# A change to a kernel

A Trainium2 kernel in Tile for eight cores. Each change is traced through the code before it is run; then its result is given, and at the end why.

## The inputs

From the reference program:

~~~python
kernel_name = 'mk_prb_d2_jaxref_r8_509bee'
~~~

The reference program's inputs, by name, type and shape, before any split over the cores:

~~~text
L0_attn_encodings: bfloat16 [32, 256, 128]
L0_attn_attn_W: bfloat16 [128, 384]
L0_attn_attn_b: bfloat16 [384]
L0_attn_out_W: bfloat16 [128, 128]
L0_attn_out_b: bfloat16 [128]
L0_ffn_Wg: bfloat16 [8, 128]
L0_ffn_W1: bfloat16 [8, 512, 128]
L0_ffn_b1: bfloat16 [8, 512]
L0_ffn_W2: bfloat16 [8, 128, 512]
L0_ffn_b2: bfloat16 [8, 128]
L1_attn_W_qkv: bfloat16 [384, 128]
L1_ffn_shared_up: bfloat16 [512, 128]
L1_ffn_shared_gate: bfloat16 [512, 128]
L1_ffn_shared_down: bfloat16 [128, 512]
L1_ffn_routed_up: bfloat16 [7, 512, 128]
L1_ffn_routed_gate: bfloat16 [7, 512, 128]
L1_ffn_routed_down: bfloat16 [7, 128, 512]
L1_ffn_router_w: bfloat16 [7, 128]
~~~

## The kernel

This version passes the check below. Parts that the changes do not touch are left out, as marked.

~~~python
import concourse.bass as bass
import concourse.tile as tile
from concourse import mybir
from concourse.kernels.custom_comms.mesh import tile_mesh_allgather_device
F32 = mybir.dt.float32
BF = mybir.dt.bfloat16
HF = mybir.dt.float16
I32 = mybir.dt.int32
ALU = mybir.AluOpType
AF = mybir.ActivationFunctionType
AX = mybir.AxisListType
ET = mybir.EngineType
GROUP = [list(range(8))]
def input_shard_spec():
    return {"L0_attn_encodings": (("core_a", "core_b", "hbm"), None, None)}
def kernel(tc, ins, outs):
    nc = tc.nc
    out = outs[0]
    PE, ACT, DVE, POOL, SP = nc.tensor, nc.scalar, nc.vector, nc.gpsimd, nc.sync
    with tc.tile_pool(name="cst", bufs=1) as cst, \
         tc.tile_pool(name="wk", bufs=1) as wk, \
         tc.tile_pool(name="rot", bufs=3) as rot, \
         tc.tile_pool(name="drm", bufs=1, space=bass.MemoryType.DRAM) as drm, \
         tc.tile_pool(name="psA", bufs=2, space=bass.MemoryType.PSUM) as psA, \
         tc.tile_pool(name="psB", bufs=2, space=bass.MemoryType.PSUM) as psB, \
         tc.tile_pool(name="psC", bufs=2, space=bass.MemoryType.PSUM) as psC, \
         tc.manual_schedule(engines={ET.PE, ET.Activation, ET.DVE, ET.Pool}):
        def pm(shape, dt=F32, name="m"):
            return psB.tile(shape, dt, name=name, tag="m")
        def pl(shape, dt=F32, name="s"):
            return psA.tile(shape, dt, name=name, tag="s", bufs=2, offset=0)
        def pa(shape, dt=F32, name="acc"):
            return psC.tile(shape, dt, name=name, tag="acc")
        def sb(shape, dt, name, tag=""):
            return cst.tile(shape, dt, name=name, tag=tag or name)
# ... lines 36 to 77 left out
        wz = sb([128, 512], BF, "wz")
        DVE.memset(wz[:], 0.0)
        wps = []
        def warm(n):
            if not wps:
                wps.append(pa([128, 512], name="wp"))
            wp = wps[0]
            for _ in range(n):
                PE.matmul(wp[:], wz[:, 0:128], wz[:], start=True, stop=True)
# ... lines 87 to 94 left out
        POOL.affine_select(out=idf[:], in_=idf[:], compare_op=ALU.is_equal, fill=0.0, base=0,
                           pattern=[[-1, 128]], channel_multiplier=1)
# ... lines 97 to 101 left out
        POOL.affine_select(out=mkb[:], in_=mkb[:], compare_op=ALU.is_ge, fill=0.0, base=0,
                           pattern=[[-32, 4], [-8, 4]], channel_multiplier=1)
        POOL.affine_select(out=mkb[:], in_=mkb[:], compare_op=ALU.is_ge, fill=0.0, base=7,
                           pattern=[[32, 4], [8, 4]], channel_multiplier=-1)
        POOL.tensor_tensor(mkb[:, 0:2, :], mkb[:, 0:2, :], mkb[:, 2:4, :], ALU.add)
        om = sb([128, 4, 32], BF, "om")
        POOL.memset(om[:], 0.0)
        for j in range(4):
            POOL.memset(om[:, j, 8 * j:8 * j + 8], 1.0)
        Pts = [sb([128, 2, 384], BF, f"Pt{i}") for i in range(6)]
        ident = sb([128, 128], BF, "ident")
        utri = sb([128, 128], HF, "utri")
        iotas = sb([128, 64, 8], HF, "iotas")
        onesq = sb([128, 128], HF, "onesq")
        etie = sb([128, 8], F32, "etie")
        scol = sb([128, 1], F32, "scol")
        nhalf = sb([128, 4], F32, "nhalf")
        def consts2():
            POOL.tensor_copy(ident[:], idf[:])
            POOL.memset(utri[:], 1.0)
            POOL.affine_select(out=utri[:], in_=utri[:], compare_op=ALU.is_gt, fill=0.0, base=0,
# ... lines 123 to 125 left out
            for r in range(2):
                POOL.iota(scol[64 * r:64 * r + 64, :], pattern=[[0, 1]], base=1000, channel_multiplier=1,
                          allow_small_or_imprecise_dtypes=True)
            POOL.memset(onesq[:], 1.0)
            POOL.iota(etie[:], pattern=[[1, 8]], base=0, channel_multiplier=0,
                      allow_small_or_imprecise_dtypes=True)
            POOL.tensor_scalar_mul(etie[:], etie[:], 1.0 / 64.0)
            POOL.memset(nhalf[:], -0.5)
        def vcopy(o, i):
            DVE.tensor_copy(o, i)
        def acopy(o, i):
            ACT.activation(o, i, AF.Copy)
        def ln_stats(src, cs, tag):
            n = len(cs)
            st = wk.tile([128, n, 6], F32, name=tag + "st")
            mv = wk.tile([128, n, 2], F32, name=tag + "mv")
            for i, c in enumerate(cs):
                DVE.bn_stats(out=st[:, i, :], in_=src[:, c, :])
            for i in range(n):
                DVE.bn_aggr(out=mv[:, i, :], in_=st[:, i, :])
            return mv
        def ln_apply(src, dst, cs, mv, rstd):
            for i, c in enumerate(cs):
                DVE.tensor_scalar(dst[:, c, :], src[:, c, :], mv[:, i, 0:1], rstd[:, i:i + 1],
                                  ALU.subtract, ALU.mult)
        class Route:
            def __init__(self, n, ne, tag, eps, gp):
                self.n, self.ne, self.tag, self.eps, self.gp = n, ne, tag, eps, gp
                self.mask = self.t([128, n, 8], "mask", HF)
                if ne < 8:
                    POOL.memset(self.mask[:], 0.0)
            def t(self, shape, name, dt=F32):
                return wk.tile(shape, dt, name=self.tag + name)
            def bc(self, a):
                return a.unsqueeze(2).to_broadcast([128, self.n, self.ne])
            def choose(self, lp):
                n, ne = self.n, self.ne
                lg = lp[:, :, 0:ne]
                m1, d = self.t([128, n], "m1"), self.t([128, n, ne], "d")
                t, m2 = self.t([128, n, ne], "t"), self.t([128, n], "m2")
                self.d = d
                return [
                    lambda: DVE.reduce_max(m1[:], lg, axis=AX.X),
                    lambda: DVE.tensor_tensor(d[:], lg, self.bc(m1[:]), ALU.subtract),
                    lambda: DVE.tensor_scalar(t[:], d[:], 0.0, -1e35, ALU.is_ge, ALU.mult),
                    lambda: DVE.tensor_tensor(t[:], t[:], d[:], ALU.add),
                    lambda: DVE.reduce_max(m2[:], t[:], axis=AX.X),
                    lambda: DVE.tensor_tensor(self.mask[:, :, 0:ne], d[:], self.bc(m2[:]), ALU.is_ge),
                ]
            def scaled(self, rstd):
                self.dr = self.t([128, self.n, self.ne], "dr")
                DVE.tensor_tensor(self.dr[:], self.d[:], self.bc(rstd), ALU.mult)
            def rank(self):
                n = self.n
                mflat = self.mask[:].rearrange("p c e -> p (c e)")
                self.rp = pm([128, 2, n * 8], name="rp")
                PE.matmul(self.rp[:, 0, :], utri[:], mflat, start=True, stop=True)
                PE.matmul(self.rp[:, 1, :], onesq[:], mflat, start=True, stop=True)
            def slots(self):
                n, gp = self.n, self.gp
                mx = self.mx = self.t([128, 8], "mx")
                return [
                    lambda: DVE.scalar_tensor_tensor(gp[:, :, 8:16], self.mask[:], 1000.0,
                                                     self.rp[:, 0, :].rearrange("p (c e) -> p c e", e=8),
                                                     ALU.mult, ALU.add),
                    lambda: DVE.reduce_max(mx[:], self.rp[:, 1, :].rearrange("p (c e) -> p e c", e=8), axis=AX.X),
                ]
            def spill(self):
                n, gp, mx = self.n, self.gp, self.mx
                top = self.t([128, 1], "top")
                hs = self.hs = self.t([128, 8], "hs")
                hb = hs[:].unsqueeze(1).to_broadcast([128, n, 8])
                v, p7 = self.t([128, n, 8], "v"), self.t([128, n], "p7")
                return [
                    lambda: DVE.tensor_tensor(mx[:], mx[:], etie[:], ALU.subtract),
                    lambda: DVE.reduce_max(top[:], mx[:], axis=AX.X),
                    lambda: DVE.tensor_scalar(hs[:], mx[:], top[:], None, ALU.is_ge),
                    lambda: DVE.tensor_tensor(v[:], gp[:, :, 8:16], hb, ALU.mult),
                    lambda: DVE.reduce_sum(p7[:], v[:], axis=AX.X),
                    lambda: DVE.tensor_scalar_add(gp[:, :, 15], p7[:], -64.0),
                ]
            def spill_index(self):
                ei, es = self.t([128, 8], "ei"), self.t([128, 1], "es")
                ex = self.ex = self.t([128, 1], "ex", I32)
                return [
                    lambda: DVE.tensor_tensor(ei[:], self.hs[:], etie[:], ALU.mult),
                    lambda: DVE.reduce_sum(es[:], ei[:], axis=AX.X),
                    lambda: DVE.tensor_scalar_mul(ex[:], es[:], 64.0),
                ]
            def expw(self):
                self.E = self.t([128, self.n, self.ne], "E")
                ACT.activation(self.E[:], self.dr[:], AF.Exp)
            def weights(self):
                n, ne, gp = self.n, self.ne, self.gp
                D, s, r = self.t([128, n, ne], "D"), self.t([128, n], "s"), self.t([128, n], "r")
                ops = [
                    lambda: DVE.tensor_tensor(D[:], self.mask[:, :, 0:ne], self.E[:], ALU.mult),
                    lambda: DVE.reduce_sum(s[:], D[:], axis=AX.X),
                ]
                if self.eps:
                    s2 = self.t([128, n], "s2")
                    ops += [
                        lambda: DVE.reduce_sum(s2[:], self.E[:], axis=AX.X),
                        lambda: DVE.scalar_tensor_tensor(s[:], s2[:], self.eps, s[:], ALU.mult, ALU.add),
                    ]
                ops += [
                    lambda: DVE.reciprocal(r[:], s[:]),
                    lambda: DVE.tensor_tensor(gp[:, :, 0:ne], D[:], self.bc(r[:]), ALU.mult),
                ]
                if ne < 8:
                    v, g7 = self.t([128, n, 7], "v2"), self.t([128, n], "g7")
                    ops += [
                        lambda: DVE.tensor_tensor(v[:], gp[:, :, 0:7],
                                                  self.hs[:, 0:7].unsqueeze(1).to_broadcast([128, n, 7]), ALU.mult),
                        lambda: DVE.reduce_sum(g7[:], v[:], axis=AX.X),
                        lambda: DVE.tensor_copy(gp[:, :, 7], g7[:]),
                    ]
                return ops
        class Dispatch:
            def __init__(self, gp, xn, xgT, PwT, name):
                self.gp, self.xn, self.xgT, self.PwT = gp, xn, xgT, PwT
                self.P, self.g, self.tp = {}, {}, {}
                self.gpT = sb([32, 4, 128], HF, name)
                self.rows_d = drm.tile([2, 32, 2, 128], HF, name=name + "d")
                self.rep = sb([128, 2, 16, 256], HF, name + "r", "reps")
            def build(self, c):
                P = rot.tile([128, 64, 8], HF, name="P", bufs=3)
                self.P[c] = P
                pb = self.gp[:, c, 8:16].unsqueeze(1).to_broadcast([128, 64, 8])
                DVE.tensor_tensor(P[:], iotas[:], pb, ALU.is_equal)
            def gather(self, c):
                gp = pm([128, 512], name="gp")
                self.g[c] = gp
                PE.matmul(gp[:], self.xn[:, c, :], self.P[c][:].rearrange("p s e -> p (s e)"), start=True, stop=True)
            def evac(self, c, eng):
                eng(self.xgT[:, :, c * 64:(c + 1) * 64], self.g[c][:].rearrange("p (s e) -> p e s", e=8))
            def rows(self, h):
                tp = pm([32, 2, 128], HF, name="tpg")
                for i in range(2):
                    b = 2 * h + i
                    PE.transpose(tp[:, i, :], self.gp[:, 2 * b:2 * b + 2, :].rearrange("p c v -> p (c v)"), idh[:])
                self.tp[h] = tp
            def rows_out(self, h):
                DVE.tensor_copy(self.gpT[:, 2 * h:2 * h + 2, :], self.tp[h][:])
            def rows_dma(self, h):
                SP.dma_start(out=self.rows_d[h], in_=self.gpT[:, 2 * h:2 * h + 2, :])
                for r in range(2):
                    src = self.rows_d[h, 16 * r:16 * r + 16].rearrange("v b t -> v (b t)")
                    SP.dma_start(out=self.rep[64 * r:64 * r + 64, h], in_=src.unsqueeze(0).to_broadcast([64, 16, 256]))
            def scatter(self, e, h, eng):
                out = self.PwT[:, e, 2 * h:2 * h + 2, :].rearrange("k b t -> k (b t)")
                if eng is DVE:
                    DVE.scalar_tensor_tensor(out, self.rep[:, h, 8 + e, :], scol[:], self.rep[:, h, e, :],
                                             ALU.is_equal, ALU.mult)
                else:
                    hot = rot.tile([128, 256], HF, name="hot", bufs=1)
                    POOL.tensor_scalar(hot[:], self.rep[:, h, 8 + e, :], scol[:], None, ALU.is_equal)
                    POOL.tensor_tensor(out, hot[:], self.rep[:, h, e, :], ALU.mult)
            def combine(self, o, b, e, y, bo, stop):
                for r in range(2):
                    PE.matmul(o[r][:, bo, :], self.PwT[64 * r:64 * r + 64, e, b, :], y[64 * r:64 * r + 64, :],
                              start=False, stop=stop, skip_group_check=True)
        tasks = {}
        def task(eng, name, dur, fn, deps=(), alloc=(), free=(), at=0.0):
            assert name not in tasks, name
            tasks[name] = dict(eng=eng, dur=dur, fn=fn, deps=list(deps), alloc=list(alloc), free=list(free), at=at,
                               idx=len(tasks), bias=0.0)
        def chain(name, ops, n, deps=(), alloc=(), free=()):
            box = []
            def first():
                box.extend(ops())
                assert len(box) == n
                box[0]()
            for i in range(n):
                task("DVE", name if i == n - 1 else f"{name}.{i}", 0.13, first if i == 0 else (lambda i=i: box[i]()),
                     deps if i == 0 else [f"{name}.{i - 1}"], alloc if i == 0 else (), free if i == n - 1 else ())
        def lat(a, b):
            return 0.2 if a["eng"] != b["eng"] else 0.12 if a["eng"] == "DVE" else 0.0
        def run_tasks():
# ... lines 305 to 313 left out
            def visit(n):
                stack = [(n, 0)]
                while stack:
                    m, i = stack.pop()
                    if i == 0:
                        if m in seen:
                            continue
                        seen.add(m)
                    us = tasks[m]["users"]
                    if i < len(us):
# ... lines 324 to 330 left out
            for n in order:
                t = tasks[n]
                rank[n] = t["dur"] + max([rank[u] + lat(t, tasks[u])
                                          for u in t["users"]], default=0.0)
            freed = {k: [0.0] * v for k, v in slots.items()}
# ... lines 336 to 339 left out
            while left:
                best = {}
                for n in ready:
                    t = tasks[n]
                    e = t["eng"]
                    st = max([t["at"]] + [end[d] + lat(tasks[d], t) for d in t["deps"]])
                    need = {}
                    ok = True
                    for a in t["alloc"]:
                        need[a] = need.get(a, 0) + 1
                    for a, k in need.items():
                        f = sorted(freed[a])
                        if len(f) < k:
                            ok = False
                            break
                        st = max(st, f[k - 1])
                    if not ok:
                        continue
                    st = max(st, eng_t.get(e, 0.0))
                    key = (max(st, eng_t.get(e, 0.0) + 0.1), -rank[n] - t["bias"], t["idx"])
                    if e not in best or key < best[e][0]:
                        best[e] = (key, st, n)
# ... lines 362 to 366 left out
                if t["eng"] == "PE" and 0.5 < st < 36.0 and not started:
                    started = n == "base0"
                    pad = 2 if n == "lg0" else 0
                    warm(0 if started else pad + int((st - eng_t.get("PE", 0.6)) / (0.43 if st < 4.5 else 0.22)))
                fin = st + t["dur"]
                end[n] = fin
                eng_t[t["eng"]] = fin
                for a in t["free"]:
                    freed[a].append(fin + 0.2)
                ready.remove(n)
                del left[n]
# ... lines 378 to 380 left out
                        ready.append(u)
                t["fn"]()
        xn = sb([128, 8, 128], HF, "xn")
        xT = sb([128, 4, 128, 2], HF, "xT")
        xTf = xT[:].rearrange("d b p r -> d (b p r)")
        xsTv = xsT[:, 0, :].rearrange("d (b p r) -> d b p r", p=128, r=2)
        wq = sb([128, 3, 128], BF, "wq")
        qT = sb([128, 1024], HF, "qT", "qT")
        km = [sb([128, 1024], HF, f"km{j}") for j in range(4)]
        bcol = sb([128, 2], F32, "bcol")
        bvb = sb([128, 1], BF, "bvb")
        abp = sb([1, 2, 128], BF, "abp")
        rs0 = sb([128, 8], F32, "rs0")
        wgh = sb([128, 2, 8], HF, "wgh")
        rwT = sb([128, 8], F32, "rwT")
        b1T = sb([128, 32], F32, "b1T")
        wvT = sb([128, 128], BF, "wvT")
        A1 = sb([128, 128], BF, "A1")
        crow = sb([1, 4, 128], BF, "crow")
        aT = sb([128, 4, 128, 2], HF, "aT")
        aTf = aT[:].rearrange("d b p r -> d (b p r)")
        dmax = sb([128, 4], F32, "dmax")
        awr = aw[:].rearrange("k (h t d) -> k t h d", t=3, d=8)
        T = {}
        def cast_w(t):
            POOL.tensor_copy(wq[:, t, :].rearrange("k (h d) -> k h d", d=8), awr[:, t, :, :])
        def cast_b():
            for i, t in enumerate((0, 2)):
                POOL.tensor_copy(abp[:, i, :].rearrange("o (h d) -> o h d", d=8),
                                 ab[:].rearrange("o (h t d) -> o t h d", t=3, d=8)[:, t, :, :])
        def bias_cols():
            T["bp"] = pm([128, 512], name="bp")
            for i in range(2):
                PE.matmul(T["bp"][:, i:i + 1], abp[:, i, :], ones[:, 0:1], start=True, stop=True)
        def bias_out():
            DVE.tensor_copy(bcol[:, 0:2], T["bp"][:, 0:2])
            DVE.tensor_copy(bvb[:], T["bp"][:, 1:2])
        def stats0(b):
            T["mv", b] = ln_stats(x_sb, (2 * b, 2 * b + 1), f"l0{b}")
        def rstd0(b):
            lnv = wk.tile([128, 2], F32, name=f"l0lv{b}")
            ACT.activation(lnv[:], T["mv", b][:, :, 1], AF.Ln, bias=epsc[:])
            ACT.activation(rs0[:, 2 * b:2 * b + 2], lnv[:], AF.Exp, scale=-0.5)
        def apply0(b):
            ln_apply(x_sb, xn, (2 * b, 2 * b + 1), T["mv", b], rs0[:, 2 * b:2 * b + 2])
        def xT0(b):
            T["xT", b] = pm([128, 2, 128], HF, name="tp")
            for i in range(2):
                PE.transpose(T["xT", b][:, i, :], xn[:, 2 * b + i, :], idh[:])
        def xT0o(b, evac):
            evac(xT[:, b, :, :].rearrange("d p r -> d r p"), T["xT", b][:])
        def qk0(b):
            sl = slice(b * 256, (b + 1) * 256)
            T["qk", b] = pm([128, 2, 256], name="qk")
            PE.matmul(T["qk", b][:, 0, :], wq[:, 1, :], xTf[:, sl], start=True, stop=True)
            PE.matmul(T["qk", b][:, 1, :], wq[:, 0, :], xTf[:, sl], start=True, stop=True)
        def q0o(b):
            sl = slice(b * 256, (b + 1) * 256)
            if b == 0:
                ACT.activation(qT[:, sl], T["qk", b][:, 1, :], AF.Identity, bias=bcol[:, 0:1])
            else:
                DVE.tensor_scalar_add(qT[:, sl], T["qk", b][:, 1, :], bcol[:, 0:1])
        def km0o(b, js):
            sl = slice(b * 256, (b + 1) * 256)
            for j in js:
                DVE.tensor_scalar_mul(km[j][:, sl], T["qk", b][:, 0, :], mk[:, j:j + 1])
        def km0s(b):
            sl = slice(b * 256, (b + 1) * 256)
            for j in range(4):
                DVE.tensor_scalar_mul(km[j][:, sl], T["kT", b][:], mk[:, j:j + 1])
        def k0o(b):
            T["kT", b] = rot.tile([128, 256], HF, name="kT", bufs=1)
            vcopy(T["kT", b][:], T["qk", b][:, 0, :])
        def v0(b):
            vp = T["v", b] = pm([128, 2, 128], name="vp")
            for i in range(2):
                c = b * 2 + i
                PE.matmul(vp[:, i, :], xTf[:, c * 128:(c + 1) * 128], wq[:, 2, :], start=True, stop=True)
        def v0o(b):
            vv = T["v", b][:].rearrange("p c (i j d) -> p c i j d", j=4, d=8)
            for j in range(4):
                DVE.tensor_copy(vm[:, j, b * 2:b * 2 + 2, :, 8 * j:8 * j + 8], vv[:, :, :, j, :])
        units = [(b, j, g2) for b in range(4) for j in range(4) for g2 in range(2)]
        ops = {}
        def qk(u):
            b, j, g2 = units[u]
            q0 = b * 256
            S = T["S", u] = pl([128, 2, 512], name="S")
            for gi in range(2):
                rs = slice(32 * (g2 * 2 + gi), 32 * (g2 * 2 + gi) + 32)
                PE.matmul(S[:, gi, 0:128], km[j][rs, q0 + 128:q0 + 256], qT[rs, q0 + 128:q0 + 256],
                          start=True, stop=True)
            for gi in range(2):
                rs = slice(32 * (g2 * 2 + gi), 32 * (g2 * 2 + gi) + 32)
                PE.matmul(S[:, gi, 128:384], km[j][rs, q0:q0 + 128], qT[rs, q0:q0 + 256],
                          start=True, stop=True)
        def expS(u):
            ACT.activation(Pts[u % 6][:], T["S", u][:, :, 0:384], AF.Exp, scale=8.0 ** -0.5)
        def mask(u):
            dg = Pts[u % 6][:, :, 0:256].rearrange("p g (b k) -> p g b k", k=128)
            POOL.affine_select(out=dg, in_=dg, compare_op=ALU.is_ge, fill=0.0, base=0,
                               pattern=[[0, 2], [0, 2], [1, 128]], channel_multiplier=-1)
        def pv(t):
            b, j, _ = units[2 * t]
            if b not in ops:
                ops[b] = pa([128, 2, 256], name="op")
            op = ops[b]
            for blk in range(2):
                for w in range(2):
                    for i in range(4):
                        Pt = Pts[(2 * t + i // 2) % 6][:, i % 2, :]
                        lhsT = vm[:, j, 2 * b + blk, i, :] if w == 0 else om[:, j, :]
                        o = op[32 * i:32 * i + 32, w, 0:256] if blk == 0 else op[32 * i:32 * i + 32, w, 128:256]
                        PE.matmul(o, lhsT, Pt[:, 128:384] if blk == 0 else Pt[:, 0:128],
                                  start=(j == 0 and blk == 0 and w == 0), stop=(j == 3 and blk == 1),
                                  skip_group_check=True, tile_position=(0, 32 * i))
        def att_rec(b):
            lnd = rot.tile([128, 256], F32, name="lnd", bufs=2)
            ACT.activation(lnd[:], ops[b][:, 1, :], AF.Ln)
            rec = rot.tile([128, 256], F32, name="rec", bufs=2)
            ACT.activation(rec[:], lnd[:], AF.Exp, scale=-1.0)
            T["rec", b] = lnd, rec
        def att_out(b):
            lnd, rec = T["rec", b]
            DVE.tensor_tensor(aTf[:, b * 256:(b + 1) * 256], ops[b][:, 0, :], rec[:], ALU.mult)
            junk = rot.tile([128, 256], BF, name="junk", bufs=1)
            DVE.tensor_tensor_reduce(junk[:], lnd[:], lnd[:], 1.0, 0.0, ALU.mult, ALU.max, dmax[:, b:b + 1])
        def centred(w, n, name):
            sm = wk.tile([n, 1], F32, name=name + "sm")
            DVE.reduce_sum(sm[:], w[:], axis=AX.X)
            DVE.tensor_scalar_mul(sm[:], sm[:], -1.0 / 128.0)
            T[name] = wk.tile([n, 128], F32, name=name + "wc")
            DVE.tensor_scalar_add(T[name][:], w[:], sm[:])
        def centredT(n, name):
            T[name + "T"] = pm([128, 8], name="tw")
            PE.transpose(T[name + "T"][:, 0:n], T[name][:], idf[0:n, 0:n])
        def wg_out():
            DVE.tensor_copy(wgh[:, 0, :], T["wgT"][:])
            DVE.tensor_tensor(wgh[:, 1, :], T["wgT"][:], wgh[:, 0, :], ALU.subtract)
        gp0 = sb([128, 8, 16], HF, "gp0")
        r0 = Route(8, 8, "r0", None, gp0)
        d0 = Dispatch(gp0, xn, sb([128, 8, 512], HF, "xg0"), sb([128, 8, 4, 128], HF, "PwT0", "PwT"), "gpT0")
        def logits0():
            T["lp"] = pm([128, 8, 8], name="lp")
            for c in range(8):
                for w in range(2):
                    PE.matmul(T["lp"][:, c, :], xsTv[:, c // 2, :, c % 2], wgh[:, w, :], start=(w == 0), stop=(w == 1))
        def tr_b1():
            T["b1"] = pm([128, 32], BF, name="tw")
            PE.transpose(T["b1"][:], b1n[:], ident[0:32, 0:32])
        def mm_crow():
            T["cr"] = pm([1, 128], name="cr")
            PE.matmul(T["cr"][:], bvb[:], ow[:], start=True, stop=True)
        def crow_out():
            DVE.tensor_tensor(crow[:], T["cr"][:].unsqueeze(1).to_broadcast([1, 4, 128]),
                              ob[:].unsqueeze(1).to_broadcast([1, 4, 128]), ALU.add)
        def tr_wv():
            T["wv"] = pm([128, 128], BF, name="tw")
            PE.transpose(T["wv"][:], wqkv1[:, 2, :], ident[:])
        def mm_A1():
            T["A1"] = pm([128, 128], name="ap_")
            PE.matmul(T["A1"][:], wqkv1[:, 0, :], wqkv1[:, 1, :], start=True, stop=True)
        for n, t in dict(x0=2.2, x1=2.6, aw=2.8, ab=3.0, x2=3.2, x3=3.2, wg=3.6, late=6.0, xst=8.0, w1=10.0, w2=14.0, qkv1=15.0,
                         l1w=30.0).items():
            task("LOAD" + n, n, 0.0, lambda: None, at=t)
        for i, t in enumerate((1, 0, 2)):
            task("POOL", f"wq{t}", 0.25, lambda t=t: cast_w(t), ["aw"])
# ... lines 548 to 550 left out
        task("DVE", "biaso", 0.14, bias_out, ["bias"], free=["m"])
        task("DVE", "mk", 0.07, lambda: DVE.tensor_tensor(mk[:], mkb[:, 0, :], mkb[:, 1, :], ALU.add))
        for b in range(4):
            task("DVE", f"stats{b}", 0.56, lambda b=b: stats0(b), [f"x{b}"])
# ... lines 555 to 571 left out
        for u in range(32):
# ... lines 573 to 575 left out
            task("ACT", f"exp{u}", 0.69, lambda u=u: expS(u), [f"S{u}"] + ([f"pv{(u - 6) // 2}"] if u >= 6 else []) +
                 ([f"exp{u - 1}"] if u else []), free=["s"])
            task("POOL", f"mask{u}", 0.58, lambda u=u: mask(u), [f"exp{u}", "consts2"])
            if u % 2 == 1:
                task("PE", f"pv{t}", 0.55, lambda t=t: pv(t), [f"mask{u - 1}", f"mask{u}", f"vo{b}"] +
                     ([f"pv{t - 1}"] if t else []), ["op"] if t % 4 == 0 else [])
        for b in range(4):
# ... lines 583 to 587 left out
        task("PE", "lg0", 0.7, logits0, ["xst", "wgo"], ["m"])
        chain("choose0", lambda: r0.choose(T["lp"]), 6, ["lg0"], free=["m"])
        task("DVE", "dr0", 0.14, lambda: r0.scaled(rs0[:]), ["choose0"] + [f"rstd{b}" for b in range(4)])
        task("ACT", "expw0", 0.17, r0.expw, ["dr0"])
# ... lines 592 to 613 left out
        NF = 2
# ... lines 615 to 619 left out
        def get_bank():
            if ("bk", 0) not in T:
                for i in range(4):
                    T["bk", i] = psA.tile([128, 512], F32, name=f"bk{i}", tag=f"bk{i}", bufs=1, offset=2048 * i)
                    banks.append(T["bk", i])
            return banks.pop(0)
        def h0(i, t):
            e, b0, nb = items[i]
            n = nb * 128
            if t == 0:
                T["hT", i] = rot.tile([128, 4, 512], HF, name="hT", bufs=4)
            m = 4 // nb
            hp = T["hp", i, t] = get_bank()
            for k in range(m):
                hc = t * m + k
                PE.matmul(hp[:, k * n:k * n + n], w1t[:, 0, e * 512 + hc * 128:e * 512 + hc * 128 + 128],
                          xg0[:, e, b0 * 128:b0 * 128 + n], start=True, stop=True)
        def gelu0(i, t):
            e, b0, nb = items[i]
            n, m = nb * 128, 4 // nb
            for k in range(m):
                hc = t * m + k
                ACT.activation(T["hT", i][:, hc, 0:n], T["hp", i, t][:, k * n:k * n + n], AF.Gelu,
                               bias=b1T[:, e * 4 + hc:e * 4 + hc + 1])
            banks.append(T["hp", i, t])
        def y0(i):
            e, b0, nb = items[i]
            yp = T["yp", i] = pm([128, nb, 128], name="yp")
            for b in range(nb):
                for hc in range(4):
                    PE.matmul(yp[:, b, :], T["hT", i][:, hc, b * 128:(b + 1) * 128], w2t[:, hc, e * 128:(e + 1) * 128],
                              start=(hc == 0), stop=(hc == 3))
        def y0o(i):
            e, b0, nb = items[i]
            if e not in ys:
                ys[e] = sb([128, 4, 128], HF, f"ys0_{e}", f"ys{e}")
            vcopy(ys[e][:, b0:b0 + nb, :], T["yp", i][:])
# ... lines 657 to 669 left out
        def comb0(i):
            e, b0, nb = items[i]
            for b in range(b0, b0 + nb):
                d0.combine(o0, b, e, ys[e][:, b, :], b, e == 7)
# ... lines 674 to 714 left out
        rts = [Route(4, 7, f"r1{h}", 1e-9, gp1[:, 4 * h:4 * h + 4, :]) for h in range(2)]
        hs = [sb([128, 4, 256], BF, f"hs{b}", f"km{b}") for b in range(4)]
        gs, us = gt[:, 0, 3584:4096], ut[:, 0, 3584:4096]
        mine = sb([128, 8, 128], BF, "mine", "xsT")
        every = sb([128, 4, 8, 256], BF, "every")
        ov = out[:, :, :].rearrange("(r b) (p q) d -> p r b (q d)", r=8, q=2)
        def x1_add(h):
            bs = slice(2 * h, 2 * h + 2)
            for r in range(2):
                DVE.tensor_tensor(x1v[:, bs, r, :], o0[r][:, bs, :], xsv[:, bs, r, :], ALU.add)
        def tpf(h):
            t = T["tpf", h] = pm([128, 4, 128], name="tpf")
            for i in range(4):
                PE.transpose(t[:, i, :], x1[:, 4 * h + i, :], idf[:])
        def x1To(h):
            T["x1T", h] = rot.tile([128, 4, 128], F32, name="x1T", bufs=1)
            (acopy if h else vcopy)(T["x1T", h][:], T["tpf", h][:])
        def stats1(h):
            mv = T["mv1", h] = ln_stats(x1, range(4 * h, 4 * h + 4), f"l1{h}")
            ve = T["ve", h] = wk.tile([128, 4], F32, name=f"l1ve{h}")
            DVE.tensor_scalar_add(ve[:], mv[:, :, 1], 1e-5)
        def rstd1(h):
            T["rs1", h] = wk.tile([128, 4], F32, name=f"l1rs{h}")
            POOL.tensor_tensor(T["rs1", h][:], T["ve", h][:], nhalf[:], ALU.pow)
        def nbias1(h):
            T["nb1", h] = wk.tile([128, 4], F32, name=f"l1nb{h}")
            DVE.scalar_tensor_tensor(T["nb1", h][:], T["mv1", h][:, :, 0], -1.0, T["rs1", h][:], ALU.mult, ALU.mult)
        def apply1(h):
            for i in range(4):
                ACT.activation(xm[:, 4 * h + i, :], x1[:, 4 * h + i, :], AF.Identity, bias=T["nb1", h][:, i:i + 1],
                               scale=T["rs1", h][:, i:i + 1])
        def logits1(h):
            lp = T["lp1", h] = pm([128, 4, 8], name="lp1")
            for i in range(4):
                PE.matmul(lp[:, i, 0:7], T["x1T", h][:, i, :], rwT[:, 0:7], start=True, stop=True)
        def xmT(h):
            tp = T["xmT", h] = pm([128, 512], HF, name="tp")
            for i in range(4):
                PE.transpose(tp[:, i * 128:(i + 1) * 128], xm[:, 4 * h + i, :], idh[:])
        def q1(h):
            qp = T["q1", h] = pm([128, 512], name="qp1")
            PE.matmul(qp[:], A1[:], xT1[:, h * 512:(h + 1) * 512], start=True, stop=True)
        def q1_out(h):
            o = qT1[:, h * 512:(h + 1) * 512]
            if h:
                ACT.activation(o, T["q1", h][:], AF.Copy, scale=128.0 ** -0.5)
            else:
                DVE.tensor_scalar_mul(o, T["q1", h][:], 128.0 ** -0.5)
        def vv1(h):
            vp = T["v1", h] = pm([128, 4, 128], name="vp1")
            for i in range(4):
                c = 4 * h + i
                PE.matmul(vp[:, i, :], xT1[:, c * 128:(c + 1) * 128], wvT[:], start=True, stop=True)
        def s1(b):
            S = T["S1", b] = pm([128, 2, 256], name="S1")
            for qb in range(2):
                PE.matmul(S[:, qb, :], qT1[:, b * 256 + qb * 128: b * 256 + qb * 128 + 128],
                          xT1[:, b * 256:(b + 1) * 256], start=True, stop=True)
        def s1m(b):
            nm = T["nm", b] = rot.tile([128, 2], F32, name="nm")
            DVE.tensor_reduce(nm[:], T["S1", b][:], op=ALU.max, axis=AX.X, negate=True)
        def s1o(b):
            mx = rot.tile([128, 2], F32, name="mxs")
            DVE.tensor_reduce(mx[:], T["S1", b][:], op=ALU.max, axis=AX.X)
            Sx = T["Sx", b] = rot.tile([128, 2, 256], F32, name="Sx", bufs=2)
            DVE.tensor_tensor(Sx[:], T["S1", b][:], mx[:].unsqueeze(2).to_broadcast([128, 2, 256]), ALU.subtract)
        def e1(b):
            Pf = rot.tile([128, 2, 256], BF, name="Pf", bufs=2)
            sm = rot.tile([128, 2], F32, name="sm")
            for qb in range(2):
                if b < 2:
                    ACT.activation(Pf[:, qb, :], T["S1", b][:, qb, :], AF.Exp, bias=T["nm", b][:, qb:qb + 1],
                                   accum_out=sm[:, qb:qb + 1])
                else:
                    ACT.activation(Pf[:, qb, :], T["Sx", b][:, qb, :], AF.Exp, accum_out=sm[:, qb:qb + 1])
            T["Pf", b] = Pf, sm
        def p1(b):
            Pf, sm = T["Pf", b]
            rc = rot.tile([128, 2], F32, name="rc")
            DVE.reciprocal(rc[:], sm[:])
            for qb in range(2):
                DVE.tensor_scalar_mul(Pf[:, qb, :], Pf[:, qb, :], rc[:, qb:qb + 1])
        def pT1(b):
            tp = T["pT1", b] = pm([128, 2, 2, 128], BF, name="tps")
            for qb in range(2):
                for kb in range(2):
                    PE.transpose(tp[:, kb, qb, :], T["Pf", b][0][:, qb, kb * 128:(kb + 1) * 128], ident[:])
        def spill_dma(h):
            gx = rot.tile([128, 512], BF, name="gx", bufs=2)
            ux = rot.tile([128, 512], BF, name="ux", bufs=2)
            dx = rot.tile([128, 4, 128], BF, name="dx", bufs=2)
            ereg = SP.value_load(rts[h].ex[0:1, 0:1], min_val=0, max_val=6)
            SP.dma_start(out=gx[:], in_=gt[:, 0, bass.ds(ereg * 512, 512)])
            SP.dma_start(out=ux[:], in_=ut[:, 0, bass.ds(ereg * 512, 512)])
            SP.dma_start(out=dx[:], in_=dt_[:, :, bass.ds(ereg * 128, 128)])
            T["spill", h] = gx, ux, dx
        def set_(k, f):
            T[k] = f()
        sgs.extend(sb([128, 256], BF, f"sg{i}") for i in range(5))
        def hp1(key, g_, u_, rhs, k):
            hp = T["hp1", key] = get_bank()
            for t, w in ((0, g_), (1, u_)):
                PE.matmul(hp[:, t * 256:t * 256 + 256], w[:, k * 128:k * 128 + 128], rhs, start=True, stop=True)
        def silu(key):
            T["sg", key] = sgs.pop(0)
            ACT.activation(T["sg", key][:], T["hp1", key][:, 0:256], AF.Silu)
        def gate(key, dst, k):
            DVE.tensor_tensor(dst[:, k, :], T["sg", key][:], T["hp1", key][:, 256:512], ALU.mult)
            banks.append(T["hp1", key])
            sgs.append(T["sg", key])
        def he1(h, e, k):
            if k == 0:
                T["hT1", h, e] = rot.tile([128, 4, 256], BF, name="hT1", tag="hT", bufs=4)
            g_, u_ = (gt[:, 0, e * 512:(e + 1) * 512], ut[:, 0, e * 512:(e + 1) * 512]) if e < 7 else T["spill", h][:2]
            hp1((h, e, k), g_, u_, d1.xgT[:, e, h * 256:h * 256 + 256], k)
        def y1(h, e):
            if e % 2 == 0:
                T["yp1", h, e // 2] = pm([128, 2, 2, 128], name="yp1")
            yp = T["yp1", h, e // 2]
            for bi in range(2):
                for hc in range(4):
                    PE.matmul(yp[:, e % 2, bi, :], T["hT1", h, e][:, hc, bi * 128:(bi + 1) * 128],
                              dt_[:, hc, e * 128:(e + 1) * 128] if e < 7 else T["spill", h][2][:, hc, :],
                              start=(hc == 0), stop=(hc == 3))
        def y1o(h, p):
            T["Y1", h, p] = sb([128, 2, 2, 128], BF, f"ys1_{p}_{h}", f"ys{p + 4 * h}")
            acopy(T["Y1", h, p][:], T["yp1", h, p][:])
        def o1_base(h):
            T["o1", h] = [pa([128, 2, 128], name="o1") for r in range(2)]
            for r in range(2):
                o = T["o1", h][r]
                first = True
                for bi in range(2):
                    b = h * 2 + bi
                    for kb in range(2):
                        PE.matmul(o[:, bi, :], pT[:, b, kb, r, :], v1[:, 2 * b + kb, :], start=first, stop=False,
                                  skip_group_check=True)
                        first = False
                    for hc in range(4):
                        PE.matmul(o[:, bi, :], hs[b][:, hc, r * 128:(r + 1) * 128],
                                  dt_[:, hc, 896:1024], start=False, stop=False, skip_group_check=True)
        def comb1(b, p):
            h, bi = b // 2, b % 2
            for i in range(2):
                d1.combine(T["o1", h], b, 2 * p + i, T["Y1", h, p][:, i, bi, :], bi, p == 3)
        def finish1(b):
            for r in range(2):
                DVE.tensor_tensor(mine[:, 2 * b + r, :], T["o1", b // 2][r][:, b % 2, :], x1[:, 2 * b + r, :], ALU.add)
        def send1(b):
            tile_mesh_allgather_device(tc, every[:, b], mine[:, 2 * b:2 * b + 2, :].rearrange("p c d -> p (c d)"),
                                       "R p f -> S p R f", replica_groups=GROUP)
            SP.dma_start(out=ov[:, :, b, :], in_=every[:, b])
        SCE, SCD = "POOL", 1.9
        first = [f"h{len(items) - 1}{t}" for t in range(2)]
        EXPB = 2
        last = len(items) - 1
        task("ACT", "ldexp0", 1.3, lambda: ACT.preload_act_table_set("exp_and_others"),
             [f"gelu{i}{t}" for i in range(len(items)) for t in range(items[i][2])])
        task("ACT", "ldsilu0", 1.3, lambda: ACT.preload_act_table_set("silu_and_others"), ["e0", "e1", "expw10"])
        for h in range(2):
            lastc = names[h][-1]
            cs = range(4 * h, 4 * h + 4)
            ev = "DVE" if h == 0 else "ACT"
            task("DVE", f"x1{h}", 0.67, lambda h=h: x1_add(h), [lastc], free=["acc", "acc"] if h == 1 else [])
            task("PE", f"tpf{h}", 0.9, lambda h=h: tpf(h), [f"x1{h}"], ["m"])
            task("ACT" if h else "DVE", f"x1To{h}", 0.6 - 0.12 * h, lambda h=h: x1To(h), [f"tpf{h}"], ["x1T"], free=["m"])
            task("DVE", f"st1{h}", 1.2, lambda h=h: stats1(h), [f"x1{h}"])
            task("POOL", f"rs1{h}", 1.0, lambda h=h: rstd1(h), [f"st1{h}"])
            task("PE", f"lg1{h}", 1.0, lambda h=h: logits1(h), [f"x1To{h}", "rwo"], ["m"], free=["x1T"])
            chain(f"ch1{h}", lambda h=h: rts[h].choose(T["lp1", h]), 6, [f"lg1{h}"], free=["m"])
            task("DVE", f"dr1{h}", 0.12, lambda h=h: rts[h].scaled(T["rs1", h][:]), [f"ch1{h}", f"rs1{h}"])
            task("DVE", f"nb1{h}", 0.07, lambda h=h: nbias1(h), [f"rs1{h}"])
            if h == 0:
                task("DVE", f"ap1{h}", 0.9, lambda: ln_apply(x1, xm, range(4), T["mv1", 0], T["rs1", 0]), [f"nb1{h}"])
            else:
                task("ACT", f"ap1{h}", 1.2, lambda h=h: apply1(h), [f"nb1{h}"])
            task("PE", f"rk1{h}", 0.15, lambda h=h: rts[h].rank(), [f"ch1{h}"], ["m"])
            chain(f"so1{h}", rts[h].slots, 2, [f"rk1{h}"], free=["m"])
            chain(f"sl1{h}", rts[h].spill, 6, [f"so1{h}"])
            task("PE", f"xmT{h}", 0.35, lambda h=h: xmT(h), [f"ap1{h}"], ["m"])
            task("ACT" if h else "DVE", f"xmTo{h}", 0.6 - 0.12 * h, lambda h=h: (acopy if h else vcopy)(xT1[:, h * 512:(h + 1) * 512], T["xmT", h][:]), [f"xmT{h}"], free=["m"])
# ... lines 896 to 899 left out
            for c in cs:
                task("DVE", f"P1{c}", 0.34, lambda c=c: d1.build(c), [f"sl1{h}"], ["P"])
                task("PE", f"g1{c}", 0.3, lambda c=c: d1.gather(c), [f"P1{c}", f"ap1{h}"], ["m"], free=["P"])
                task(ev, f"go1{c}", 0.6, lambda c=c, ev=ev: d1.evac(c, vcopy if ev == "DVE" else acopy), [f"g1{c}"], free=["m"])
            for b in (2 * h, 2 * h + 1):
# ... lines 905 to 912 left out
                task("ACT", f"pTo{b}", 0.48, lambda b=b: acopy(pT[:, b, :, :, :], T["pT1", b][:]), [f"pT{b}"], free=["m"])
            chain(f"ix1{h}", rts[h].spill_index, 3, [f"sl1{h}"])
            task("ACT", f"expw1{h}", 0.15, lambda h=h: rts[h].expw(), [f"dr1{h}", f"ldexp{h}"])
            chain(f"wt1{h}", rts[h].weights, 9, [f"expw1{h}", f"sl1{h}"])
            task("PE", f"rw1{h}", 0.2, lambda h=h: d1.rows(h), [f"wt1{h}"], ["m"])
            task("DVE", f"ro1{h}", 0.2, lambda h=h: d1.rows_out(h), [f"rw1{h}"], free=["m"])
            task("SP", f"gx{h}", 1.0, lambda h=h: spill_dma(h), [f"ix1{h}"])
            task("SP", f"rep1{h}", 6.0, lambda h=h: d1.rows_dma(h), [f"ro1{h}"] + [f"sc0{e}{k}" for e in range(8) for k in range(2)])
            def sg_deps(h, e):
                return ["ldsilu1" if h == 1 or e >= EXPB else "ldsilu0"]
            for b in (2 * h, 2 * h + 1):
                for k in range(4):
# ... lines 925 to 927 left out
                    task("ACT", "sil" + key, 0.27, lambda key=key: silu(key), ["hp" + key] + sg_deps(h, 0), ["sg"])
                    task("DVE", "mul" + key, 0.34, lambda b=b, k=k, key=key: gate(key, hs[b], k), ["sil" + key], free=["b", "sg"])
            for e in range(8):
                for k in range(4):
                    key = f"{h}{e}{k}"
                    task("PE", "hp" + key, 0.28, lambda h=h, e=e, k=k: he1(h, e, k), [f"go1{c}" for c in cs] + ["l1w"] + first +
                         ([f"gx{h}"] if e == 7 else []) + ([f"hp{h}{e}{k - 1}"] if k else []) +
                         ([f"hp{h}{e - 1}3"] if e and not k else []), ["b"] + ([] if k else ["hT"]))
                    task("ACT", "silu" + key, 0.27, lambda h=h, e=e, k=k: silu((h, e, k)), ["hp" + key] + sg_deps(h, e), ["sg"])
                    task("DVE", "mul" + key, 0.34, lambda h=h, e=e, k=k: gate((h, e, k), T["hT1", h, e], k), ["silu" + key],
                         free=["b", "sg"])
                task("PE", f"y1{h}{e}", 0.56, lambda h=h, e=e: y1(h, e), [f"mul{h}{e}{k}" for k in range(4)] +
                     ([f"y1{h}{e - 1}"] if e else []), [] if e % 2 else ["m"], free=["hT"])
                task(SCE, f"sc1{h}{e}", SCD, lambda h=h, e=e: d1.scatter(e, h, POOL if SCE == "POOL" else DVE), [f"rep1{h}", names[1][-1]])
            task("PE", f"base1{h}", 1.7, lambda h=h: o1_base(h), [f"muls{b}{k}" for b in (2 * h, 2 * h + 1) for k in range(4)] +
                 [f"pTo{b}" for b in (2 * h, 2 * h + 1)] + [f"v1o{h}"], ["acc", "acc"])
            for p in range(4):
                task("ACT", f"y1o{h}{p}", 0.48, lambda h=h, p=p: y1o(h, p), [f"y1{h}{2 * p + 1}"], free=["m"])
                dp = [f"y1o{h}{p}", f"base1{h}", f"sc1{h}{2 * p}", f"sc1{h}{2 * p + 1}"]
                if p < 3:
                    task("PE", f"cb1{h}{p}", 0.5, lambda h=h, p=p: [comb1(b, p) for b in (2 * h, 2 * h + 1)], dp)
                else:
                    for b in (2 * h, 2 * h + 1):
                        task("PE", f"cb1l{b}", 0.3, lambda b=b, p=p: comb1(b, p), dp + [f"cb1{h}{q}" for q in range(3)])
            for b in (2 * h, 2 * h + 1):
                task("DVE", f"fin{b}", 0.5, lambda b=b: finish1(b), [f"cb1l{b}"], free=["acc"])
                task("POOL", f"send{b}", 3.0, lambda b=b: send1(b), [f"fin{b}"] + ([f"send{b - 1}"] if b else []))
        task("ACT", "ldexp1", 1.3, lambda: ACT.preload_act_table_set("exp_and_others"),
             [f"silu0{e}{k}" for e in range(EXPB) for k in range(4)] + [f"sils{b}{k}" for b in range(2) for k in range(4)] +
             ["s1o2", "dr11"])
        task("ACT", "ldsilu1", 1.3, lambda: ACT.preload_act_table_set("silu_and_others"), ["e2", "e3", "expw11"])
        for n, t in tasks.items():
            if n[:6] in ("choose", "rank0", "slots0", "weight", "rows00", "rows01", "rowso0") or n in ("dr0", "expw0"):
                t["bias"] = 15.0
            if n[:4] in ("y100", "y101", "y102", "y103", "y104", "y105", "y106", "y107", "y1o0", "sc10", "cb10",
                         "fin0", "fin1") or n in ("send0", "send1", "base10", "cb1l0", "cb1l1"):
                t["bias"] = 12.0
            if n.split(".")[0] in ("x10", "tpf0", "x1To0", "st10", "rs10", "lg10", "ch10", "dr10", "nb10", "ap10", "rk10",
                                   "so10", "sl10", "xmT0", "xmTo0", "q10", "q1o0", "P10", "P11", "P12", "P13", "g10", "g11",
                                   "g12", "g13", "go10", "go11", "go12", "go13"):
                t["bias"] = 25.0
            if n.split(".")[0] in ("s10", "s11", "s1o0", "s1o1", "e0", "e1", "p10", "p11", "expw10", "wt10", "dr10", "ldsilu0",
                                   "rw10", "ro10", "ix10"):
                t["bias"] = 30.0
            if n[:4] in ("hps2", "hps3") or n[:5] in ("sils2", "sils3", "muls2", "muls3") or n == "base11":
                t["bias"] = 10.0
        run_tasks()
~~~

## The check

Each version is built for the chip and then run in the instruction-level simulator with its race detector on. The run must end, and the outputs must be finite and agree with the reference within bounds. A version can fail by a data race, a semaphore race, a deadlock, NaN or inf, wrong values, a read of memory that it has not written, or a refusal by the build. The simulator fills memory that was never written with NaN and refuses most reads of bytes that still belong to an earlier tile. Tile gives a tile its slot at its first write; tiles of one tag take their slots in the order in which the code first writes them, while other ready work may be reordered; a deadlock over slots is found when the kernel is built.

## Change 1, to the kernel above

~~~diff
--- before.py
+++ after.py
@@ -183,12 +183,12 @@
                 PE.matmul(self.rp[:, 1, :], onesq[:], mflat, start=True, stop=True)
             def slots(self):
                 n, gp = self.n, self.gp
-                mx = self.mx = self.t([128, 8], "mx")
+                mx = self.mx = chk[:, 4:12] if self.ne == 8 else self.t([128, 8], "mx")[:]
                 return [
                     lambda: DVE.scalar_tensor_tensor(gp[:, :, 8:16], self.mask[:], 1000.0,
                                                      self.rp[:, 0, :].rearrange("p (c e) -> p c e", e=8),
                                                      ALU.mult, ALU.add),
-                    lambda: DVE.reduce_max(mx[:], self.rp[:, 1, :].rearrange("p (c e) -> p e c", e=8), axis=AX.X),
+                    lambda: DVE.reduce_max(mx, self.rp[:, 1, :].rearrange("p (c e) -> p e c", e=8), axis=AX.X),
                 ]
             def spill(self):
                 n, gp, mx = self.n, self.gp, self.mx
@@ -197,9 +197,9 @@
                 hb = hs[:].unsqueeze(1).to_broadcast([128, n, 8])
                 v, p7 = self.t([128, n, 8], "v"), self.t([128, n], "p7")
                 return [
-                    lambda: DVE.tensor_tensor(mx[:], mx[:], etie[:], ALU.subtract),
-                    lambda: DVE.reduce_max(top[:], mx[:], axis=AX.X),
-                    lambda: DVE.tensor_scalar(hs[:], mx[:], top[:], None, ALU.is_ge),
+                    lambda: DVE.tensor_tensor(mx, mx, etie[:], ALU.subtract),
+                    lambda: DVE.reduce_max(top[:], mx, axis=AX.X),
+                    lambda: DVE.tensor_scalar(hs[:], mx, top[:], None, ALU.is_ge),
                     lambda: DVE.tensor_tensor(v[:], gp[:, :, 8:16], hb, ALU.mult),
                     lambda: DVE.reduce_sum(p7[:], v[:], axis=AX.X),
                     lambda: DVE.tensor_scalar_add(gp[:, :, 15], p7[:], -64.0),
@@ -399,7 +399,8 @@
         crow = sb([1, 4, 128], BF, "crow")
         aT = sb([128, 4, 128, 2], HF, "aT")
         aTf = aT[:].rearrange("d b p r -> d (b p r)")
-        dmax = sb([128, 4], F32, "dmax")
+        chk = sb([128, 32], F32, "chk")
+        POOL.memset(chk[:], 0.0)
         awr = aw[:].rearrange("k (h t d) -> k t h d", t=3, d=8)
         T = {}
         def cast_w(t):
@@ -504,7 +505,7 @@
             lnd, rec = T["rec", b]
             DVE.tensor_tensor(aTf[:, b * 256:(b + 1) * 256], ops[b][:, 0, :], rec[:], ALU.mult)
             junk = rot.tile([128, 256], BF, name="junk", bufs=1)
-            DVE.tensor_tensor_reduce(junk[:], lnd[:], lnd[:], 1.0, 0.0, ALU.mult, ALU.max, dmax[:, b:b + 1])
+            DVE.tensor_tensor_reduce(junk[:], lnd[:], lnd[:], 1.0 / 25.0, 0.0, ALU.mult, ALU.max, chk[:, b:b + 1])
         def centred(w, n, name):
             sm = wk.tile([n, 1], F32, name=name + "sm")
             DVE.reduce_sum(sm[:], w[:], axis=AX.X)
@@ -864,6 +865,46 @@
             tile_mesh_allgather_device(tc, every[:, b], mine[:, 2 * b:2 * b + 2, :].rearrange("p c d -> p (c d)"),
                                        "R p f -> S p R f", replica_groups=GROUP)
             SP.dma_start(out=ov[:, :, b, :], in_=every[:, b])
+        slow = sb([128, 8, 128], BF, "slow", "xn")
+        bad = sb([128, 1], HF, "bad")
+        fcol = sb([128, 1], I32, "fcol")
+        regs = {}
+        ENG = {"PE": (ET.PE, PE), "ACT": (ET.Activation, ACT), "DVE": (ET.DVE, DVE), "POOL": (ET.Pool, POOL)}
+        def check_ops(h):
+            r = rts[h]
+            ms = r.t([128, 1], "ms")
+            return [
+                lambda: DVE.tensor_reduce(ms[:], r.mask[:], op=ALU.add, axis=AX.XY),
+                lambda: DVE.tensor_scalar(chk[:, 28 + h:29 + h], ms[:], 8.0, 100.0, ALU.not_equal, ALU.mult),
+                lambda: DVE.scalar_tensor_tensor(chk[:, 12 + 8 * h:20 + 8 * h], r.hs[:], -200.0, r.mx, ALU.mult, ALU.add),
+            ]
+        def bad_ops():
+            top = wk.tile([128, 1], F32, name="chktop")
+            return [
+                lambda: DVE.reduce_max(top[:], chk[:], axis=AX.X),
+                lambda: DVE.tensor_scalar(bad[:], top[:], 64.0, None, ALU.is_gt),
+            ]
+        def bad_sum():
+            T["bad"] = pm([128, 8], name="bads")
+            PE.matmul(T["bad"][:, 0:1], onesq[:], bad[:], start=True, stop=True)
+        def bad_out():
+            DVE.tensor_scalar(fcol[:], T["bad"][:, 0:1], 0.0, None, ALU.is_gt)
+        def bad_load(e):
+            regs[ENG[e][0]] = ENG[e][1].value_load(fcol[0:1, 0:1], min_val=0, max_val=1)
+        def bad_hint():
+            T["hint"] = tc.switch_hint(regs, 2, "slow")
+        def slow_path():
+            for arm in tc.Switch(regs, 2, "slow"):
+                if arm == 1:
+                    p = pm([128, 512], name="sp")
+                    PE.matmul(p[:], ident[:], wz[:], start=True, stop=True)
+                    ACT.activation(slow[:, 0:4, :], p[:].rearrange("p (a b) -> p a b", b=128), AF.Copy)
+                    DVE.tensor_copy(slow[:, 4:8, :], slow[:, 0:4, :])
+                    POOL.tensor_copy(slow[:, 4:5, :], slow[:, 0:1, :])
+        def pick(b):
+            DVE.copy_predicated(mine[:, 2 * b:2 * b + 2, :], fcol[:].unsqueeze(2).to_broadcast([128, 2, 128]),
+                                slow[:, 2 * b:2 * b + 2, :])
+        POOL.memset(slow[:], 0.0)
         SCE, SCD = "POOL", 1.9
         first = [f"h{len(items) - 1}{t}" for t in range(2)]
         EXPB = 2
@@ -951,11 +992,21 @@
                         task("PE", f"cb1l{b}", 0.3, lambda b=b, p=p: comb1(b, p), dp + [f"cb1{h}{q}" for q in range(3)])
             for b in (2 * h, 2 * h + 1):
                 task("DVE", f"fin{b}", 0.5, lambda b=b: finish1(b), [f"cb1l{b}"], free=["acc"])
-                task("POOL", f"send{b}", 3.0, lambda b=b: send1(b), [f"fin{b}"] + ([f"send{b - 1}"] if b else []))
+                task("DVE", f"pick{b}", 0.3, lambda b=b: pick(b), [f"fin{b}", "slow"])
+                task("POOL", f"send{b}", 3.0, lambda b=b: send1(b), [f"pick{b}"] + ([f"send{b - 1}"] if b else []))
         task("ACT", "ldexp1", 1.3, lambda: ACT.preload_act_table_set("exp_and_others"),
              [f"silu0{e}{k}" for e in range(EXPB) for k in range(4)] + [f"sils{b}{k}" for b in range(2) for k in range(4)] +
              ["s1o2", "dr11"])
         task("ACT", "ldsilu1", 1.3, lambda: ACT.preload_act_table_set("silu_and_others"), ["e2", "e3", "expw11"])
+        for h in range(2):
+            chain(f"chk{h}", lambda h=h: check_ops(h), 3, [f"sl1{h}"])
+        chain("bad", bad_ops, 2, ["chk0", "chk1"])
+        task("PE", "bads", 0.1, bad_sum, ["bad"], ["m"])
+        task("DVE", "bado", 0.1, bad_out, ["bads"], free=["m"])
+        for e in ENG:
+            task(e, f"bload{e}", 0.1, lambda e=e: bad_load(e), ["bado"])
+        task("SW", "hint", 0.0, bad_hint, [f"bload{e}" for e in ENG])
+        task("SW", "slow", 0.1, slow_path, ["hint", "hp043"], ["m", "m"], free=["m", "m"])
         for n, t in tasks.items():
             if n[:6] in ("choose", "rank0", "slots0", "weight", "rows00", "rows01", "rowso0") or n in ("dr0", "expw0"):
                 t["bias"] = 15.0
~~~

### Trace

1. The hunks, in order.
 - `slots`: `mx` becomes the AP `chk[:, 4:12]` for `ne == 8`, or the AP of a `wk` tile for `ne == 7`.
 - `spill`: the same AP is used without `[:]`.
 - Setup: `dmax` [128,4] is replaced by `chk` [128,32] F32 in `cst`, with a traced `POOL.memset(chk[:], 0.0)`.
 - `att_out`: the reduce goes to `chk[:, b:b + 1]`, scale 1/25.
 - After `send1`: new `slow` [128,8,128] BF under tag "xn", `bad`, `fcol`, check functions, register loads, a two-arm `tc.Switch`, `pick`, and a bare `POOL.memset(slow[:], 0.0)`.
 - Tasks: `pick{b}` between `fin{b}` and `send{b}`; chains `chk0`, `chk1`, `bad`; tasks `bads`, `bado`, `bload*`, `hint`, `slow`.

2. Columns of `chk`. `att_out` writes 0..3 for b = 0..3. Route r0 uses 4..11. `check_ops(0)` writes 12..19 and column 28; `check_ops(1)` writes 20..27 and column 29. Columns 30 and 31 keep the zero of the memset. No ranges overlap and 30 ≤ 32. Does `bad_ops` read an unwritten column? The memset covers all 32, so it does not.

3. Name timing for `chk`. `Route.slots` is defined above the line `chk = sb(...)`. It is a closure over a local of `kernel`, and it is called from a chain's `first()` inside `run_tasks()`, the final line. The name is bound by then. The `[128, 8]` shape is unchanged, so `reduce_max(mx, ...)` and the subtract with `etie` keep their shapes.

4. Values of the check. For r1 the mask marks two of seven experts on four chunks per partition, so the sum over XY is 8 absent ties, and `not_equal` 8.0 gives 0. `r.hs * -200 + r.mx` puts the spill expert far below 64, leaving the other counts to be compared with 64. For r0, columns 4..11 hold the counts minus `etie`. The spill expert of r0 is not masked out of its columns, so its count could exceed 64 and set the flag, if r0 goes through `spill`. The r0 task lines are left out; `Route(8, 8, ...)` has no `ne < 8` spill weight, so no verdict rests here.

5. PE and PSUM for the flag. `bad` is HF and `onesq` is HF, so the matmul operands match. `T["bad"]` is [128,8] F32 from `pm`, one column written with `start=True` and only that column read. `bads` allocates "m" and `bado` frees it. `fcol` is I32 in SBUF, written over all 128 partitions. Each operand is legal for its engine; GpSimd, which the Trainium skill says cannot access PSUM, touches only `slow` and `fcol`.

6. The Switch arm. `p` is one "m" tile, written by PE, read by ACT with a Copy into `slow[:, 0:4, :]`, then DVE copies to `slow[:, 4:8, :]`, then POOL rewrites `slow[:, 4:5, :]`. All operands are SBUF for POOL. The inputs `ident` and `wz` are written earlier. How `run_tasks` treats the engine "SW" is left out in part; the printed part uses `eng_t.get(e, 0.0)`, which accepts a new name.

7. Task dependencies. `slow` waits for `hint` and `hp043`; `pick{b}` waits for `fin{b}` and `slow`; `send{b}` waits for `pick{b}`. `hp043` is made for h=0, e=4, k=3. Nothing on the path to `hp043` needs `pick`. The task graph has no cycle. That covers only the edges named in tasks; tile slots add further edges.

8. Slots under tag "xn". `xn = sb([128, 8, 128], HF, "xn")` has an empty tag argument, and `sb` uses `tag=tag or name`, so its tag is "xn". `slow = sb([128, 8, 128], BF, "slow", "xn")` has the same tag. The pool is `cst` with `bufs=1`. Both tiles are 2048 bytes per partition, so size is no issue, and one slot serves both in turn.

9. Which of the two is written first? `xn` is written by `apply0(b)`, which calls `ln_apply(x_sb, xn, ...)`. That function is only called as a task body, and task bodies run at `t["fn"]()` inside `run_tasks()`. `run_tasks()` is printed as the last line of the kernel. `POOL.memset(slow[:], 0.0)` is not wrapped in a function or a task. It stands just above `SCE, SCD = "POOL", 1.9`, so it is traced while the tasks are still being registered, before any `t["fn"]()`. The first write to `slow` therefore precedes the first write to `xn`, although `tile()` for `xn` came first.

10. Does that order merely reverse the use? The slot goes to `slow` at the memset. `slow` stays live until its last accessor: the arm's writes and `pick(3)`, which reads `slow[:, 6:8, :]` on DVE. The first write of `xn` needs that slot and so must wait for the release of `slow`, which follows `pick(3)`.

11. Follow the wait. `apply0(0)` on DVE waits for `pick(3)`. `pick(3)` waits for `fin3`, whose output needs `x1`, from `o0`, from the `xg0` gather, whose operand `self.xn[:, c, :]` is `xn`. So `pick(3)` lies behind the write of `xn` both by data and by DVE order, since DVE is in `manual_schedule(engines={...})` and keeps its traced order. The cycle is: `xn` first write → release of `slow` → `pick(3)` → `xn` first write. It does not depend on timing.

12. Can another reused tag show the harmless form? `mine` takes tag "xsT" and `hs` takes `km{b}`, but their first writes are `finish1` and `gate`, both task bodies reached after the older tile's last reads. `slow` differs in exactly this: its memset is traced at setup. The other new bare memset, on `chk`, has its own tag "chk" and waits for no one.

13. Remaining place: `pick` with `copy_predicated`, mask `fcol` broadcast [128,2,128] I32, data BF, destination `mine`. `mine` is written by `fin{b}` and `slow` is fully zeroed by the memset, so no unwritten byte is read there.

14. Weighing. The flag threshold of r0 in step 4 is only possible and would show after a full run. The slot cycle of steps 9 to 11 is certain on every schedule and is met when slots are assigned, before any value is computed. The forecast is a deadlock over the single "xn" slot, found at the build.

Verdict before the run: it deadlocks (chance of passing: 4 in 100).

### Result

The version deadlocked.

~~~text
concourse.bass_interp.DeadlockException: Deadlock detected!
Tile xn_194 (needed by I-304, InstTensorScalarPtr from kernel.py::149) is waiting for a slot of tag 'xn' (without tag= or offset=, a tile's tag is its name) of pool 'cst' (bufs=1); all of that tag's slots are held by slow_249.
If the tiles on a line above must be live at the same time, raise bufs= for their tag or give some of them another tag.
Core 0, ins I-305, InstTensorScalarPtr from kernel.py::149 deadlocked waiting for instruction I-304, InstTensorScalarPtr from kernel.py::149 to start in instruction I-305
Core 0, ins I-309, InstTensorCopy from kernel.py::417 deadlocked waiting for instruction I-305, InstTensorScalarPtr from kernel.py::149 to start in instruction I-309
Core 0, ins I-310, InstTensorCopy from kernel.py::418 deadlocked waiting for instruction I-309, InstTensorCopy from kernel.py::417 to start in instruction I-310
Core 0, ins I-311, InstTensorScalarPtr from kernel.py::149 deadlocked waiting for instruction I-310, InstTensorCopy from kernel.py::418 to start in instruction I-311
Core 0, ins I-312, InstTensorScalarPtr from kernel.py::149 deadlocked waiting for instruction I-311, InstTensorScalarPtr from kernel.py::149 to start in instruction I-312
Core 0, ins I-318, InstMatmult from kernel.py::430 deadlocked waiting for instruction I-304, InstTensorScalarPtr from kernel.py::149 to complete in instruction I-318
Core 0, ins I-319, InstMatmult from kernel.py::430 deadlocked waiting for instruction I-305, InstTensorScalarPtr from kernel.py::149 to complete in instruction I-319
Core 0, ins I-319, InstMatmult from kernel.py::430 deadlocked waiting for instruction I-318, InstMatmult from kernel.py::430 to start in instruction I-319
Core 0, ins I-321, InstTensorScalarPtr from kernel.py::14
~~~

## Trying a fix

Steps 8 to 11 found this fault. `xn_194`, needed by I-304 from `ln_apply`, waits for the only slot of tag 'xn', held by `slow_249` since the bare `POOL.memset(slow[:], 0.0)`. Zeroing as a task after the last `xn` gathers repairs it and keeps the shared tag.

~~~diff
--- before.py
+++ after.py
@@ -905,5 +905,4 @@
             DVE.copy_predicated(mine[:, 2 * b:2 * b + 2, :], fcol[:].unsqueeze(2).to_broadcast([128, 2, 128]),
                                 slow[:, 2 * b:2 * b + 2, :])
-        POOL.memset(slow[:], 0.0)
         SCE, SCD = "POOL", 1.9
         first = [f"h{len(items) - 1}{t}" for t in range(2)]
@@ -1007,5 +1006,6 @@
             task(e, f"bload{e}", 0.1, lambda e=e: bad_load(e), ["bado"])
         task("SW", "hint", 0.0, bad_hint, [f"bload{e}" for e in ENG])
-        task("SW", "slow", 0.1, slow_path, ["hint", "hp043"], ["m", "m"], free=["m", "m"])
+        task("POOL", "slowz", 0.6, lambda: POOL.memset(slow[:], 0.0), ["chk1", "xmT1"] + [f"g1{c}" for c in range(4, 8)])
+        task("SW", "slow", 0.1, slow_path, ["hint", "hp043", "slowz"], ["m", "m"], free=["m", "m"])
         for n, t in tasks.items():
             if n[:6] in ("choose", "rank0", "slots0", "weight", "rows00", "rows01", "rowso0") or n in ("dr0", "expw0"):
~~~

`chk1` follows `x11`, hence likely every read of `xn`; the gathers `g14` to `g17` and `xmT1` also cover the reads of chunks 4 to 7 of `xm`, should its left-out line share the tag. `slow` is then zeroed before the Switch and every `pick`, with no added space. The new edges close no task cycle. What remains is whatever the early deadlock hid: the Switch, the I32 predicate over BF data, or a flag raised wrongly. Chance of passing: 80 in 100.

The patched version passed the check.

The pass confirms that `slow` can share `xn`'s slot once its zeroing is traced later; it was not run on a chip. The patch cures the fault but adds more order than the printed lines need. The edges to `xmT1` and to `g14` to `g17` guard a guess that left-out `xm` shares the tag, and can place the Switch later in the trace. "Likely every read of `xn`" also rests on left-out lines. A separate tag would also break the cycle, but its 2048 bytes per partition would not fit: the pools already take nearly all of the about 208 KiB.

## Why change 1 failed

The rule that decides the case is stated by the check: a tile gets its slot at its first write, not at the `tile()` call. For a tag with one slot, like 'xn' in the `bufs=1` pool `cst`, the first write of a later tile of the same tag then waits until the earlier tile is released.

Before the change no printed line but `xn`'s own used its tag, so the late first write of `xn` in a task body had no rival.

On a chip. The build stops while the instructions are being ordered, so no program exists and nothing reaches a chip.

The trace in hindsight. Steps 9 to 11 decided it and hold.

Step 5 is false in "touches only `slow` and `fcol`": the change also adds `POOL.memset(chk[:], 0.0)`.

Step 4 left open, on unprinted r0 task lines, whether columns 4..11 could exceed 64. Its plain statement that they hold the counts minus `etie` is unsupported: `etie` is subtracted only in `spill`, which no printed line runs for r0. The patched version keeps those columns, and a set flag would copy zeros into `mine`. Its pass indicates that the flag stayed clear in that run. Step 6 rested on left-out lines of `run_tasks`.

To carry over. When a new tile takes an existing tile's tag in a `bufs=1` pool, compare where the two first writes are traced, not where the `tile()` calls stand. A bare setup write takes the slot ahead of a tile first written in a deferred task.
